# A change to a kernel

A Trainium2 kernel in Tile for eight cores. Each change is traced through the code before it is run; then its result is given, and at the end why.

## The inputs

From the reference program:

~~~python
kernel_name = 'mk_xattn_ffn_d1_seqx_r4_a95ef8'
~~~

The reference program's inputs, by name, type and shape, before any split over the cores:

~~~text
x: bfloat16 [8, 256, 512]
ctx_512: bfloat16 [8, 256, 128]
L0_ffn_gate_w: bfloat16 [512, 8]
L0_ffn_w_gate: bfloat16 [8, 512, 352]
L0_ffn_w_up: bfloat16 [8, 512, 352]
L0_ffn_w_down: bfloat16 [8, 352, 512]
L0_ffn_sw_gate: bfloat16 [512, 704]
L0_ffn_sw_up: bfloat16 [512, 704]
L0_ffn_sw_down: bfloat16 [704, 512]
~~~

## The kernel

This version passes the check below.

~~~python
import concourse.bass as bass
import concourse.tile as tile
from concourse import mybir
from concourse.masks import make_identity
from concourse.libnrt import PhysicalAddress
from concourse.replica_groups import get_dma_mask_from_physical, logical_to_physical_core_id
ACT = mybir.ActivationFunctionType
ALU = mybir.AluOpType
BF = mybir.dt.bfloat16
F32 = mybir.dt.float32
I32 = mybir.dt.int32
MESH = ("core_a", "core_b", "hbm")
def input_shard_spec():
    return {"x": (MESH, None, None), "ctx_512": (MESH, None, None)}
def route_to(arm, rank):
    first = arm.logical - arm.logical % 8
    phys = logical_to_physical_core_id(first + rank, arm.node_id_4)
    pa = PhysicalAddress.from_phys(phys)
    return pa.pnc, arm.pa.rid, get_dma_mask_from_physical(arm.pa.phys, phys)
def kernel(tc, ins, outs):
    nc = tc.nc
    x, ctx, out = ins["x"], ins["ctx_512"], outs[0]
    with (
        tc.sbuf_pool(name="wts", bufs=1) as wp,
        tc.sbuf_pool(name="const", bufs=1) as cp,
        tc.sbuf_pool(name="work", bufs=2) as sp,
        tc.sbuf_pool(name="hid", bufs=3) as hp,
        tc.psum_pool(name="ps_sc", bufs=2) as ps_sc,
        tc.psum_pool(name="ps_1", bufs=1) as ps_1,
        tc.psum_pool(name="ps_m", bufs=1) as ps_m,
    ):
        x_sb = cp.tile([128, 2, 512], BF, name="x_sb")
        nc.sync.dma_start(x_sb[:, 0, :], x[0, 0:128, :])
        ctx_sb = cp.tile([128, 2, 128], BF, name="ctx_sb")
        nc.scalar.dma_start(ctx_sb[:], ctx[0].rearrange("(p n) c -> p n c", n=2))
        nc.sync.dma_start(x_sb[:, 1, :], x[0, 128:256, :])
        gw = wp.tile([128, 4, 8], BF, name="gw")
        nc.sync.dma_start(gw[:], ins["L0_ffn_gate_w"].rearrange("(k p) e -> p k e", p=128))
        wg_s = wp.tile([128, 4, 704], BF, name="wg_s")
        wu_s = wp.tile([128, 4, 704], BF, name="wu_s")
        wd_s = wp.tile([128, 6, 512], BF, name="wd_s")
        nc.sync.dma_start(wg_s[:], ins["L0_ffn_sw_gate"].rearrange("(k p) h -> p k h", p=128))
        nc.sync.dma_start(wu_s[:], ins["L0_ffn_sw_up"].rearrange("(k p) h -> p k h", p=128))
        nc.sync.dma_start(wd_s[:, 0:5, :], ins["L0_ffn_sw_down"][0:640, :].rearrange("(t p) d -> p t d", p=128))
        nc.sync.dma_start(wd_s[0:64, 5, :], ins["L0_ffn_sw_down"][640:704, :])
        wdn = ins["L0_ffn_w_down"].rearrange("e h d -> (e h) d")
        wg_r = wp.tile([128, 4, 2816], BF, name="wg_r")
        wu_r = wp.tile([128, 4, 2816], BF, name="wu_r")
        wd_r = wp.tile([128, 22, 512], BF, name="wd_r")
        for e in range(8):
            nc.sync.dma_start(wg_r[:, :, e * 352 : (e + 1) * 352], ins["L0_ffn_w_gate"][e].rearrange("(k p) h -> p k h", p=128))
            nc.sync.dma_start(wu_r[:, :, e * 352 : (e + 1) * 352], ins["L0_ffn_w_up"][e].rearrange("(k p) h -> p k h", p=128))
            a, b = (352 * e) // 128, (352 * (e + 1)) // 128
            nc.sync.dma_start(wd_r[:, a:b, :], wdn[a * 128 : b * 128, :].rearrange("(t p) d -> p t d", p=128))
        E_T = mybir.EngineType
        with tc.manual_schedule(engines={E_T.PE, E_T.Activation, E_T.DVE, E_T.Pool}):
            _body(tc, nc, out, x_sb, ctx_sb, gw, wg_s, wu_s, wd_s, wg_r, wu_r, wd_r, cp, sp, hp, ps_sc, ps_1, ps_m)
K2_MAX = 192.0
def _body(tc, nc, out, x_sb, ctx_sb, gw, wg_s, wu_s, wd_s, wg_r, wu_r, wd_r, cp, sp, hp, ps_sc, ps_1, ps_m):
    E_T = mybir.EngineType
    jm = cp.tile([128, 128], I32, name="jm")
    nc.gpsimd.iota(jm[:], pattern=[[1, 128]], base=0, channel_multiplier=-1)
    pidx = cp.tile([128, 1], I32, name="pidx")
    nc.gpsimd.iota(pidx[:], pattern=[[0, 1]], base=0, channel_multiplier=1)
    vaug = cp.tile([128, 2, 8, 17], BF, name="vaug")
    nc.gpsimd.memset(vaug[:], 1.0)
    mhalf = cp.tile([128, 1], F32, name="mhalf")
    nc.vector.memset(mhalf[:], -0.5)
    junk = cp.tile([128, 512], BF, name="junk")
    nc.vector.memset(junk[:], 0.0)
    ones = cp.tile([128, 1], BF, name="ones")
    nc.vector.memset(ones[:], 1.0)
    ident = cp.tile([128, 128], BF, name="ident")
    nc.vector.tensor_scalar(ident[:], jm[:], 0, None, ALU.is_equal)
    podd = cp.tile([128, 1], I32, name="podd")
    nc.vector.tensor_scalar(podd[:], pidx[:], 4, 1, ALU.logical_shift_right, ALU.bitwise_and)
    msk = cp.tile([128, 2], F32, name="msk")
    nc.vector.tensor_copy(msk[:, 1:2], podd[:])
    nc.vector.tensor_scalar(msk[:, 0:1], msk[:, 1:2], -1.0, 1.0, ALU.mult, ALU.add)
    def warm(n):
        w = ps_1.tile([128, 512], F32, name="warm", tag="y")
        for _ in range(n):
            nc.tensor.matmul(w[:], lhsT=ident[:], rhs=junk[:], start=True, stop=True)
    sq = cp.tile([128, 16, 16], F32, name="sq")
    nc.scalar.activation(sq[:].rearrange("p h d -> p (h d)"), ctx_sb[:].rearrange("p n c -> p (n c)"), ACT.Square)
    kT_ps = ps_1.tile([128, 2, 128], BF, name="kT_ps", tag="sch")
    for tt in range(2):
        nc.tensor.transpose(kT_ps[:, tt, :], ctx_sb[:, tt, :], ident[:])
    kT = cp.tile([128, 2, 256], BF, name="kT")
    for p in range(2):
        nc.scalar.activation(kT[:, p, :], kT_ps[:].rearrange("p a b -> p (a b)"), ACT.Copy, scale=msk[:, p : p + 1])
    qs, qT = {}, {}
    n_st = {}
    def rstd_of(mv):
        rs = sp.tile([128, 1], F32, name="rs")
        ve = sp.tile([128, 1], F32, name="ve")
        nc.vector.tensor_scalar(ve[:], mv[:, 1:2], 1e-5, None, ALU.add)
        nc.gpsimd.tensor_tensor(rs[:], ve[:], mhalf[:], ALU.pow)
        return rs
    def stats(st):
        st6 = sp.tile([128, 6], F32, name="st6")
        nc.vector.bn_stats(st6[:], x_sb[:, st, :])
        mv = sp.tile([128, 2], F32, name="mv")
        nc.vector.bn_aggr(mv[:], st6[:])
        n_st[st] = (mv, rstd_of(mv))
    def queries(st):
        mv, rs = n_st[st]
        q = cp.tile([128, 2, 4, 8, 16], BF, name=f"q{st}")
        nc.vector.tensor_scalar(
            q[:, 0].rearrange("p g j d -> p j g d"), x_sb[:, st, :].rearrange("p (j g d) -> p j g d", j=8, g=4), mv[:, 0:1], rs[:], ALU.subtract, ALU.mult
        )
        nc.vector.tensor_copy(q[:, 1].rearrange("p g j d -> p (g j d)"), q[:, 0].rearrange("p g j d -> p (g j d)"))
        qs[st] = q
    def queries_t(st, p):
        if p == 0:
            qT[st] = cp.tile([128, 2, 512], BF, name=f"qT{st}")
        qT_ps = ps_1.tile([128, 4, 128], BF, name="qT_ps", tag="y")
        for g in range(4):
            nc.tensor.transpose(qT_ps[:, g, :], qs[st][:, p, g].rearrange("p j d -> p (j d)"), ident[:])
        nc.vector.tensor_copy(qT[st][:, p, :], qT_ps[:].rearrange("p g s -> p (g s)"))
    flag1 = cp.tile([1, 1], I32, name="flag1")
    regs = []
    def check_keys():
        k2 = sp.tile([128, 16], F32, name="k2")
        nc.vector.reduce_sum(k2[:], sq[:], axis=mybir.AxisListType.X)
        ok = sp.tile([128, 16], BF, name="ok")
        ok1 = sp.tile([128, 1], BF, name="ok1")
        nc.vector.tensor_scalar(ok[:], k2[:], K2_MAX, None, ALU.is_le, op1=ALU.add, accum_out=ok1[:])
        cnt = ps_1.tile([1, 1], F32, name="cnt", tag="sch")
        nc.tensor.matmul(cnt[:], lhsT=ok1[:], rhs=ones[:], start=True, stop=True)
        nc.scalar.activation(flag1[:], cnt[:], ACT.Copy)
    def load_flag():
        regs.append(nc.values_load(flag1[0:1, 0:1], engines=[E_T.PE, E_T.DVE], skip_runtime_bounds_check_because="only compared with a constant"))
    def shift_scores(st):
        with tc.If(regs[0] < 2048, preferred_fallthrough_block=False):
            q = qs[st]
            km = sp.tile([128, 2, 256], BF, name="km")
            on = sp.tile([128, 2], F32, name="on")
            oi = sp.tile([128, 1], I32, name="oi")
            for p in range(2):
                nc.vector.tensor_scalar(km[:, p, :], kT[:, p, :], msk[:, p : p + 1], None, ALU.mult)
                nc.vector.tensor_scalar(oi[:], pidx[:], 30, None, ALU.bitwise_and)
                nc.vector.tensor_scalar(on[:, p : p + 1], oi[:], 16 * (1 - p), None, ALU.is_equal)
                nc.vector.tensor_scalar(kT[:, p, :], km[:, p, :], on[:, p : p + 1], None, ALU.add)
            raw_ps = ps_1.tile([128, 4, 128], BF, name="raw_ps", tag="y")
            for g in range(4):
                nc.tensor.transpose(raw_ps[:, g, :], q[:, 0, g].rearrange("p j d -> p (j d)"), ident[:])
            raw = sp.tile([128, 512], BF, name="raw")
            nc.vector.tensor_copy(raw[:], raw_ps[:].rearrange("p g s -> p (g s)"))
            neg = sp.tile([128, 4, 4, 2], F32, name="neg")
            for r in range(4):
                for p in range(2):
                    sc = ps_sc.tile([128, 4, 256], F32, name="sc_t", tag="sc")
                    for g in range(4):
                        nc.tensor.matmul(
                            sc[:, g, :],
                            lhsT=raw[32 * r : 32 * r + 32, g * 128 : g * 128 + 128],
                            rhs=km[32 * r : 32 * r + 32, p, :],
                            start=True, stop=True, tile_position=(32 * r, 0),
                        )
                    nc.vector.reduce_max(neg[:, :, r, p : p + 1].rearrange("p g o -> p (g o)"), sc[:], axis=mybir.AxisListType.X, negate=True)
            hi = sp.tile([128, 4, 4, 2], BF, name="hi")
            nc.vector.tensor_copy(hi[:], neg[:])
            for p in range(2):
                q5 = q[:, p].rearrange("p g (r q) d -> p g r q d", q=2)
                nc.vector.tensor_copy(q5[:, :, :, 1 - p, 0], hi[:, :, :, p])
                nc.vector.tensor_tensor(q5[:, :, :, 1 - p, 1], neg[:, :, :, p], hi[:, :, :, p], ALU.subtract)
    Es, x1s, s6s, xTs, cbs, mvs = {}, {}, {}, {}, {}, {}
    CH = [(rr, p, tt) for rr in range(2) for p in range(2) for tt in range(2)]
    def att_init(st):
        Es[st] = cp.tile([128, 2, 8, 4, 128], BF, name=f"E{st}")
        x1s[st] = cp.tile([128, 512], F32, name=f"x1_{st}")
        s6s[st] = cp.tile([128, 4, 6], F32, name=f"st6b{st}")
    def score_mm(st, c, r2, dst):
        rr, p, tt = CH[c]
        r = rr * 2 + r2
        nc.tensor.matmul(
            dst, lhsT=kT[32 * r : 32 * r + 32, p, tt * 128 : tt * 128 + 128], rhs=qT[st][32 * r : 32 * r + 32, p, :],
            start=True, stop=True, tile_position=(32 * r, 0),
        )
    def chunk(st, c, alone=False):
        rr, p, tt = CH[c]
        Ev = Es[st][:].rearrange("p n (r q) g s -> p n r q (g s)", q=2)
        if alone:
            sc = ps_1.tile([128, 2, 512], F32, name="sch", tag="sch")
        else:
            sc = ps_sc.tile([128, 2, 512], F32, name="sc", tag="sc")
        for r2 in range(2):
            score_mm(st, c, r2, sc[:, r2, :])
        nc.scalar.activation(Ev[:, tt, rr * 2 : rr * 2 + 2, p, :], sc[:], ACT.Exp, scale=0.25)
    pvs = {}
    def pv_mm(st, rr, p):
        if p == 0:
            pvs[st] = ps_m.tile([128, 16, 17], F32, name="pv", tag="m")
        pv = pvs[st]
        for j in (4 * rr + p, 4 * rr + 2 + p):
            for g in range(4):
                for tt in range(2):
                    nc.tensor.matmul(pv[:, (j % 4) * 4 + g, :], lhsT=Es[st][:, tt, j, g, :], rhs=vaug[:, tt, j, :], start=tt == 0, stop=tt == 1)
    def att_out(st, rr, p):
        pv = pvs[st][:].rearrange("s (r q g) d -> s r q g d", r=2, q=2)[:, :, p]
        rec = sp.tile([128, 2, 4, 1], F32, name="rec")
        nc.vector.reciprocal(rec[:], pv[:, :, :, 16:17])
        at = sp.tile([128, 2, 4, 16], F32, name="at")
        nc.vector.tensor_tensor(at[:], pv[:, :, :, 0:16], rec[:].broadcast_to([128, 2, 4, 16]), ALU.mult)
        half = lambda t: t.rearrange("s (r q c) -> s r q c", r=4, q=2)[:, 2 * rr : 2 * rr + 2, p, :]
        x1v = half(x1s[st][:])
        nc.vector.tensor_tensor(x1v, at[:].rearrange("s r g d -> s r (g d)"), half(x_sb[:, st, :]), ALU.add)
        nc.vector.bn_stats(s6s[st][:, rr * 2 + p, :], x1v)
    def ln2(st):
        mv = sp.tile([128, 2], F32, name="mvb")
        nc.vector.bn_aggr(mv[:], s6s[st][:])
        mvs[st] = (mv, rstd_of(mv))
    def xt(st, pool, tag):
        mv, rs = mvs[st]
        xn = sp.tile([128, 512], BF, name="xn")
        xT_ps = pool.tile([128, 4, 128], BF, name="xT_ps", tag=tag)
        xT = cp.tile([128, 4, 128], BF, name=f"xT{st}")
        for rr in range(2):
            h = slice(rr * 256, rr * 256 + 256)
            nc.vector.tensor_scalar(xn[:, h], x1s[st][:, h], mv[:, 0:1], rs[:], ALU.subtract, ALU.mult)
            for k in (2 * rr, 2 * rr + 1):
                nc.tensor.transpose(xT_ps[:, k, :], xn[:, k * 128 : (k + 1) * 128], ident[:])
        for rr in range(2):
            nc.vector.tensor_copy(xT[:, 2 * rr : 2 * rr + 2, :], xT_ps[:, 2 * rr : 2 * rr + 2, :])
        xTs[st] = xT
    combs = {}
    def route(st, pool, tag):
        xT = xTs[st]
        lg = pool.tile([128, 8], F32, name="lg", tag=tag)
        for k in range(4):
            nc.tensor.matmul(lg[:], lhsT=xT[:, k, :], rhs=gw[:, k, :], start=k == 0, stop=k == 3)
        lgs = sp.tile([128, 8], F32, name="lgs")
        nc.vector.tensor_copy(lgs[:], lg[:])
        top = sp.tile([128, 8], F32, name="top")
        nc.vector.max(top[:], lgs[:])
        sh = sp.tile([128, 8], F32, name="sh")
        nc.vector.tensor_scalar(sh[:], lgs[:], top[:, 0:1], None, ALU.subtract)
        ex = sp.tile([128, 8], F32, name="ex")
        sm = sp.tile([128, 1], F32, name="sm")
        nc.scalar.activation(ex[:], sh[:], ACT.Exp, accum_out=sm[:])
        mk = sp.tile([128, 8], F32, name="mk")
        nc.vector.tensor_scalar(mk[:], lgs[:], top[:, 1:2], 0.5, ALU.is_ge, ALU.mult)
        rc = sp.tile([128, 1], F32, name="rc")
        nc.vector.reciprocal(rc[:], sm[:])
        comb = sp.tile([128, 8], BF, name="comb")
        nc.vector.scalar_tensor_tensor(comb[:], ex[:], rc[:], mk[:], ALU.mult, ALU.mult)
        combs[st] = comb
    def spread(st, hf):
        if hf == 0:
            cbs[st] = cp.tile([128, 8, 128], BF, name=f"cb{st}")
        cb_ps = ps_m.tile([128, 4, 128], F32, name="cb_ps", tag="m")
        for e in range(4):
            c = hf * 4 + e
            nc.tensor.matmul(cb_ps[:, e, :], lhsT=combs[st][:, c : c + 1].broadcast_to([128, 128]), rhs=ident[:], start=True, stop=True)
        nc.scalar.activation(cbs[st][:, hf * 4 : hf * 4 + 4, :], cb_ps[:], ACT.Copy)
    every = cp.tile([128, 8, 2, 512], BF, name="every")
    mine = cp.tile([128, 2, 512], BF, name="mine")
    size = lambda t: 64 if t == ("s", 5) else 128
    S_T, R_T = [("s", i) for i in range(6)], [("r", i) for i in range(22)]
    class Group:
        def __init__(self, st, tiles):
            self.st, self.tiles = st, tiles
        def up(self):
            st, grp, n = self.st, self.tiles, len(self.tiles)
            self.gu = gu = ps_sc.tile([128, 2, 4, 128], F32, name="gu", tag="sc")
            for w, (ws, wr) in enumerate(((wg_s, wg_r), (wu_s, wu_r))):
                for i, t in enumerate(grp):
                    src, m = (ws if t[0] == "s" else wr), size(t)
                    for k in range(4):
                        nc.tensor.matmul(gu[0:m, w, i, :], lhsT=src[:, k, t[1] * 128 : t[1] * 128 + m], rhs=xTs[st][:, k, :], start=k == 0, stop=k == 3)
        def act(self):
            st, grp, gu = self.st, self.tiles, self.gu
            th = hp.tile([128, 4, 128], F32, name="th")
            s1 = hp.tile([128, 4, 128], BF, name="s1")
            s2 = hp.tile([128, 4, 128], BF, name="s2")
            if st == 0:
                hh = hp.tile([128, 4, 128], BF, name="hh", bufs=4)
            else:
                hh = hp.tile([128, 4, 128], BF, name="hh1", bufs=9)
            self.hh = hh
            segs = []
            for i, t in enumerate(grp):
                key = (size(t), t[0])
                if segs and segs[-1][2] == key:
                    segs[-1][1] = i + 1
                else:
                    segs.append([i, i + 1, key])
            for a, b, (m, kind) in segs:
                nc.scalar.activation(th[0:m, a:b, :], gu[0:m, 0, a:b, :], ACT.Tanh, scale=0.5)
                nc.vector.scalar_tensor_tensor(s1[0:m, a:b, :], th[0:m, a:b, :], 1.0, gu[0:m, 0, a:b, :], ALU.add, ALU.mult)
                if kind == "s":
                    nc.vector.scalar_tensor_tensor(hh[0:m, a:b, :], s1[0:m, a:b, :], 0.5, gu[0:m, 1, a:b, :], ALU.mult, ALU.mult)
                else:
                    nc.vector.tensor_tensor(s2[0:m, a:b, :], s1[0:m, a:b, :], gu[0:m, 1, a:b, :], ALU.mult)
            rects = []
            for i, t in enumerate(grp):
                p0 = 0 if t[0] == "r" else 128
                while p0 < 128:
                    e = (t[1] * 128 + p0) // 352
                    p1 = min(128, (e + 1) * 352 - t[1] * 128, 64 if p0 == 32 else 128)
                    if rects and rects[-1][2:] == [0, 128, e] and (p0, p1) == (0, 128):
                        rects[-1][1] = i + 1
                    else:
                        rects.append([i, i + 1, p0, p1, e])
                    p0 = p1
            for a, b, p0, p1, e in rects:
                nc.vector.tensor_tensor(
                    hh[p0:p1, a:b, :], s2[p0:p1, a:b, :], cbs[st][p0:p1, e : e + 1, :].broadcast_to([p1 - p0, b - a, 128]), ALU.mult
                )
        def down(self, y, h, first, last):
            for i, t in enumerate(self.tiles):
                m = size(t)
                nc.tensor.matmul(
                    y, lhsT=self.hh[0:m, i, :], rhs=(wd_s if t[0] == "s" else wd_r)[0:m, t[1], h],
                    start=first and i == 0, stop=last and i == len(self.tiles) - 1,
                )
    def send(cc, n, st, h):
        for arm in tc.SwitchCoreId([E_T.Pool, E_T.SP]):
            rank = arm.logical % 8
            pid, rid, mask = route_to(arm, 0)
            cc.remote_dma(every[:, rank, st, h], mine[:, st, h], remote_sem=cc.sems[n], pid=pid, routing_id=rid, dma_engine_mask=mask)
            if rank == 0:
                first = arm.logical
                total = sum(
                    bin(get_dma_mask_from_physical(logical_to_physical_core_id(first + r, arm.node_id_4), arm.pa.phys)).count("1")
                    for r in range(8)
                )
                cc.wait_inc(cc.sems[n], total, acquire=[every[:, :, st, h]])
                w = h.stop - h.start
                nb = 4 if w == 512 else 8
                for b in range(0, 8, nb):
                    nc.sync.dma_start(
                        out[b : b + nb, st * 128 : st * 128 + 128, h].rearrange("b p d -> p b d"), every[:, b : b + nb, st, h]
                    )
    stats(0)
    check_keys()
    queries(0)
    load_flag()
    shift_scores(0)
    queries_t(0, 0)
    nc.gpsimd.tensor_copy(vaug[:, :, :, 0:16], ctx_sb[:].rearrange("p n (j d) -> p n j d", d=16))
    att_init(0)
    att_init(1)
    chunk(0, 0)
    chunk(0, 1)
    queries_t(0, 1)
    stats(1)
    queries(1)
    chunk(0, 2)
    shift_scores(1)
    chunk(0, 3)
    pv_mm(0, 0, 0)
    chunk(0, 4)
    queries_t(1, 0)
    chunk(0, 5)
    att_out(0, 0, 0)
    pv_mm(0, 0, 1)
    queries_t(1, 1)
    chunk(0, 6)
    att_out(0, 0, 1)
    chunk(0, 7)
    pv_mm(0, 1, 0)
    att_out(0, 1, 0)
    chunk(1, 0)
    chunk(1, 1)
    pv_mm(0, 1, 1)
    att_out(0, 1, 1)
    ln2(0)
    chunk(1, 2)
    warm(2)
    chunk(1, 3)
    warm(1)
    pv_mm(1, 0, 0)
    chunk(1, 4, True)
    xt(0, ps_1, "y")
    t0, t1 = S_T[0:5] + R_T + S_T[5:6], R_T + S_T
    g0 = [Group(0, t0[i : i + 4]) for i in range(0, 28, 4)]
    cuts = [0, 4, 8, 12, 16, 20, 24, 26, 28]
    g1 = [Group(1, t1[a:b]) for a, b in zip(cuts, cuts[1:])]
    ALL = slice(0, 512)
    with tc.collective(replica_groups=[list(range(8))], shared_outs=[every[:]], sems=3) as cc:
        def down0(i):
            g0[i].down(y0[:], ALL, i == 0, i == 6)
        route(0, ps_1, "y")
        y0 = ps_1.tile([128, 512], F32, name="y0", tag="y")
        g0[0].up()
        att_out(1, 0, 0)
        g0[0].act()
        pv_mm(1, 0, 1)
        att_out(1, 0, 1)
        chunk(1, 5, True)
        g0[1].up()
        spread(0, 0)
        g0[1].act()
        chunk(1, 6, True)
        g0[2].up()
        down0(0)
        spread(0, 1)
        g0[2].act()
        chunk(1, 7, True)
        g0[3].up()
        pv_mm(1, 1, 0)
        down0(1)
        g0[3].act()
        att_out(1, 1, 0)
        g0[4].up()
        pv_mm(1, 1, 1)
        down0(2)
        g0[4].act()
        att_out(1, 1, 1)
        ln2(1)
        g0[5].up()
        down0(3)
        xt(1, ps_m, "m")
        g0[5].act()
        g0[6].up()
        down0(4)
        route(1, ps_m, "m")
        g0[6].act()
        g1[0].up()
        down0(5)
        spread(1, 0)
        g1[0].act()
        g1[1].up()
        down0(6)
        spread(1, 1)
        nc.vector.tensor_tensor(mine[:, 0, :], y0[:], x1s[0][:], ALU.add)
        g1[1].act()
        send(cc, 0, 0, ALL)
        A, B = slice(0, 256), slice(256, 512)
        ya = ps_1.tile([128, 512], F32, name="ya", tag="y")
        yb = ps_1.tile([128, 512], F32, name="yb", tag="sch")
        n = len(g1)
        def downa(i):
            g1[i].down(ya[:, 0:256], A, i == 0, i == n - 1)
        def downb(i):
            g1[i].down(yb[:, 0:256], B, i == 0, i == n - 1)
        for i in range(2, n):
            g1[i].up()
            g1[i].act()
            downa(i - 2)
        downa(n - 2)
        for i in range(0, 4):
            downb(i)
        downa(n - 1)
        nc.vector.tensor_tensor(mine[:, 1, A], ya[:, 0:256], x1s[1][:, A], ALU.add)
        send(cc, 1, 1, A)
        for i in range(4, n):
            downb(i)
        nc.vector.tensor_tensor(mine[:, 1, B], yb[:, 0:256], x1s[1][:, B], ALU.add)
        send(cc, 2, 1, B)
~~~

## The check

Each version is built for the chip and then run in the instruction-level simulator with its race detector on. The run must end, and the outputs must be finite and agree with the reference within bounds. A version can fail by a data race, a semaphore race, a deadlock, NaN or inf, wrong values, a read of memory that it has not written, or a refusal by the build. The simulator fills memory that was never written with NaN and refuses most reads of bytes that still belong to an earlier tile. Tile gives a tile its slot at its first write; tiles of one tag take their slots in the order in which the code first writes them, while other ready work may be reordered; a deadlock over slots is found when the kernel is built.

## Change 1, to the kernel above

~~~diff
--- before.py
+++ after.py
@@ -62,6 +62,8 @@
     nc.gpsimd.iota(jm[:], pattern=[[1, 128]], base=0, channel_multiplier=-1)
     pidx = cp.tile([128, 1], I32, name="pidx")
     nc.gpsimd.iota(pidx[:], pattern=[[0, 1]], base=0, channel_multiplier=1)
+    jidx = cp.tile([128, 8], I32, name="jidx")
+    nc.gpsimd.iota(jidx[:], pattern=[[1, 8]], base=0, channel_multiplier=0)
     vaug = cp.tile([128, 2, 8, 17], BF, name="vaug")
     nc.gpsimd.memset(vaug[:], 1.0)
     mhalf = cp.tile([128, 1], F32, name="mhalf")
@@ -72,11 +74,10 @@
     nc.vector.memset(ones[:], 1.0)
     ident = cp.tile([128, 128], BF, name="ident")
     nc.vector.tensor_scalar(ident[:], jm[:], 0, None, ALU.is_equal)
-    podd = cp.tile([128, 1], I32, name="podd")
-    nc.vector.tensor_scalar(podd[:], pidx[:], 4, 1, ALU.logical_shift_right, ALU.bitwise_and)
-    msk = cp.tile([128, 2], F32, name="msk")
-    nc.vector.tensor_copy(msk[:, 1:2], podd[:])
-    nc.vector.tensor_scalar(msk[:, 0:1], msk[:, 1:2], -1.0, 1.0, ALU.mult, ALU.add)
+    hidx = cp.tile([128, 1], I32, name="hidx")
+    nc.vector.tensor_scalar(hidx[:], pidx[:], 4, None, ALU.logical_shift_right)
+    msk = cp.tile([128, 8], F32, name="msk")
+    nc.vector.tensor_tensor(msk[:], hidx[:].broadcast_to([128, 8]), jidx[:], ALU.is_equal)
     def warm(n):
         w = ps_1.tile([128, 512], F32, name="warm", tag="y")
         for _ in range(n):
@@ -86,9 +87,11 @@
     kT_ps = ps_1.tile([128, 2, 128], BF, name="kT_ps", tag="sch")
     for tt in range(2):
         nc.tensor.transpose(kT_ps[:, tt, :], ctx_sb[:, tt, :], ident[:])
-    kT = cp.tile([128, 2, 256], BF, name="kT")
-    for p in range(2):
-        nc.scalar.activation(kT[:, p, :], kT_ps[:].rearrange("p a b -> p (a b)"), ACT.Copy, scale=msk[:, p : p + 1])
+    kT = cp.tile([128, 8, 256], BF, name="kT")
+    def keys(js):
+        for j in js:
+            nc.scalar.activation(kT[:, j, :], kT_ps[:].rearrange("p a b -> p (a b)"), ACT.Copy, scale=msk[:, j : j + 1])
+    keys((0, 2))
     qs, qT = {}, {}
     n_st = {}
     def rstd_of(mv):
@@ -111,13 +114,17 @@
         )
         nc.vector.tensor_copy(q[:, 1].rearrange("p g j d -> p (g j d)"), q[:, 0].rearrange("p g j d -> p (g j d)"))
         qs[st] = q
+    qps = {}
     def queries_t(st, p):
+        qps[st, p] = ps_1.tile([128, 4, 128], BF, name="qT_ps", tag="y")
+        transposes(qps[st, p], qs[st], p)
+    def transposes(dst, q, p):
+        for g in range(4):
+            nc.tensor.transpose(dst[:, g, :], q[:, p, g].rearrange("p j d -> p (j d)"), ident[:])
+    def queries_e(st, p):
         if p == 0:
             qT[st] = cp.tile([128, 2, 512], BF, name=f"qT{st}")
-        qT_ps = ps_1.tile([128, 4, 128], BF, name="qT_ps", tag="y")
-        for g in range(4):
-            nc.tensor.transpose(qT_ps[:, g, :], qs[st][:, p, g].rearrange("p j d -> p (j d)"), ident[:])
-        nc.vector.tensor_copy(qT[st][:, p, :], qT_ps[:].rearrange("p g s -> p (g s)"))
+        nc.vector.tensor_copy(qT[st][:, p, :], qps[st, p][:].rearrange("p g s -> p (g s)"))
     flag1 = cp.tile([1, 1], I32, name="flag1")
     regs = []
     def check_keys():
@@ -126,7 +133,7 @@
         ok = sp.tile([128, 16], BF, name="ok")
         ok1 = sp.tile([128, 1], BF, name="ok1")
         nc.vector.tensor_scalar(ok[:], k2[:], K2_MAX, None, ALU.is_le, op1=ALU.add, accum_out=ok1[:])
-        cnt = ps_1.tile([1, 1], F32, name="cnt", tag="sch")
+        cnt = ps_m.tile([1, 1], F32, name="cnt", tag="m")
         nc.tensor.matmul(cnt[:], lhsT=ok1[:], rhs=ones[:], start=True, stop=True)
         nc.scalar.activation(flag1[:], cnt[:], ACT.Copy)
     def load_flag():
@@ -134,50 +141,35 @@
     def shift_scores(st):
         with tc.If(regs[0] < 2048, preferred_fallthrough_block=False):
             q = qs[st]
-            km = sp.tile([128, 2, 256], BF, name="km")
-            on = sp.tile([128, 2], F32, name="on")
+            raw = sp.tile([128, 512], BF, name="raw")
+            nc.vector.tensor_copy(raw[:], qps[st, 0][:].rearrange("p g s -> p (g s)"))
+            km = sp.tile([128, 256], BF, name="km")
+            on = sp.tile([128, 1], F32, name="on")
             oi = sp.tile([128, 1], I32, name="oi")
-            for p in range(2):
-                nc.vector.tensor_scalar(km[:, p, :], kT[:, p, :], msk[:, p : p + 1], None, ALU.mult)
-                nc.vector.tensor_scalar(oi[:], pidx[:], 30, None, ALU.bitwise_and)
-                nc.vector.tensor_scalar(on[:, p : p + 1], oi[:], 16 * (1 - p), None, ALU.is_equal)
-                nc.vector.tensor_scalar(kT[:, p, :], km[:, p, :], on[:, p : p + 1], None, ALU.add)
-            raw_ps = ps_1.tile([128, 4, 128], BF, name="raw_ps", tag="y")
-            for g in range(4):
-                nc.tensor.transpose(raw_ps[:, g, :], q[:, 0, g].rearrange("p j d -> p (j d)"), ident[:])
-            raw = sp.tile([128, 512], BF, name="raw")
-            nc.vector.tensor_copy(raw[:], raw_ps[:].rearrange("p g s -> p (g s)"))
-            neg = sp.tile([128, 4, 4, 2], F32, name="neg")
-            for r in range(4):
-                for p in range(2):
-                    sc = ps_sc.tile([128, 4, 256], F32, name="sc_t", tag="sc")
-                    for g in range(4):
-                        nc.tensor.matmul(
-                            sc[:, g, :],
-                            lhsT=raw[32 * r : 32 * r + 32, g * 128 : g * 128 + 128],
-                            rhs=km[32 * r : 32 * r + 32, p, :],
-                            start=True, stop=True, tile_position=(32 * r, 0),
-                        )
-                    nc.vector.reduce_max(neg[:, :, r, p : p + 1].rearrange("p g o -> p (g o)"), sc[:], axis=mybir.AxisListType.X, negate=True)
-            hi = sp.tile([128, 4, 4, 2], BF, name="hi")
+            neg = sp.tile([128, 4, 8], F32, name="neg")
+            nc.vector.tensor_scalar(oi[:], pidx[:], -2, None, ALU.bitwise_and)
+            for j in range(8):
+                nc.vector.tensor_scalar(km[:], kT[:, j, :], msk[:, j : j + 1], None, ALU.mult)
+                nc.vector.tensor_scalar(on[:], oi[:], 16 * (j ^ 1), None, ALU.is_equal)
+                nc.vector.tensor_scalar(kT[:, j, :], km[:], on[:], None, ALU.add)
+                sc = ps_sc.tile([128, 4, 256], F32, name="sc_t", tag="sc")
+                for g in range(4):
+                    nc.tensor.matmul(sc[:, g, :], lhsT=raw[:, g * 128 : g * 128 + 128], rhs=km[:], start=True, stop=True)
+                nc.vector.reduce_max(neg[:, :, j], sc[:], axis=mybir.AxisListType.X, negate=True)
+            hi = sp.tile([128, 4, 8], BF, name="hi")
             nc.vector.tensor_copy(hi[:], neg[:])
             for p in range(2):
-                q5 = q[:, p].rearrange("p g (r q) d -> p g r q d", q=2)
-                nc.vector.tensor_copy(q5[:, :, :, 1 - p, 0], hi[:, :, :, p])
-                nc.vector.tensor_tensor(q5[:, :, :, 1 - p, 1], neg[:, :, :, p], hi[:, :, :, p], ALU.subtract)
+                for i in range(4):
+                    j = 2 * i + p
+                    nc.vector.tensor_copy(q[:, p, :, j ^ 1, 0], hi[:, :, j])
+                    nc.vector.tensor_tensor(q[:, p, :, j ^ 1, 1], neg[:, :, j], hi[:, :, j], ALU.subtract)
+            transposes(qps[st, 0], q, 0)
     Es, x1s, s6s, xTs, cbs, mvs = {}, {}, {}, {}, {}, {}
     CH = [(rr, p, tt) for rr in range(2) for p in range(2) for tt in range(2)]
     def att_init(st):
         Es[st] = cp.tile([128, 2, 8, 4, 128], BF, name=f"E{st}")
         x1s[st] = cp.tile([128, 512], F32, name=f"x1_{st}")
         s6s[st] = cp.tile([128, 4, 6], F32, name=f"st6b{st}")
-    def score_mm(st, c, r2, dst):
-        rr, p, tt = CH[c]
-        r = rr * 2 + r2
-        nc.tensor.matmul(
-            dst, lhsT=kT[32 * r : 32 * r + 32, p, tt * 128 : tt * 128 + 128], rhs=qT[st][32 * r : 32 * r + 32, p, :],
-            start=True, stop=True, tile_position=(32 * r, 0),
-        )
     def chunk(st, c, alone=False):
         rr, p, tt = CH[c]
         Ev = Es[st][:].rearrange("p n (r q) g s -> p n r q (g s)", q=2)
@@ -186,7 +178,8 @@
         else:
             sc = ps_sc.tile([128, 2, 512], F32, name="sc", tag="sc")
         for r2 in range(2):
-            score_mm(st, c, r2, sc[:, r2, :])
+            j = 4 * rr + 2 * r2 + p
+            nc.tensor.matmul(sc[:, r2, :], lhsT=kT[:, j, tt * 128 : tt * 128 + 128], rhs=qT[st][:, p, :], start=True, stop=True)
         nc.scalar.activation(Ev[:, tt, rr * 2 : rr * 2 + 2, p, :], sc[:], ACT.Exp, scale=0.25)
     pvs = {}
     def pv_mm(st, rr, p):
@@ -336,27 +329,32 @@
     stats(0)
     check_keys()
     queries(0)
+    queries_t(0, 0)
     load_flag()
+    keys((1, 3, 4, 6, 5, 7))
     shift_scores(0)
-    queries_t(0, 0)
+    queries_e(0, 0)
     nc.gpsimd.tensor_copy(vaug[:, :, :, 0:16], ctx_sb[:].rearrange("p n (j d) -> p n j d", d=16))
     att_init(0)
     att_init(1)
     chunk(0, 0)
+    queries_t(0, 1)
     chunk(0, 1)
-    queries_t(0, 1)
+    queries_e(0, 1)
     stats(1)
     queries(1)
+    queries_t(1, 0)
     chunk(0, 2)
-    shift_scores(1)
     chunk(0, 3)
     pv_mm(0, 0, 0)
     chunk(0, 4)
-    queries_t(1, 0)
+    shift_scores(1)
+    queries_e(1, 0)
+    att_out(0, 0, 0)
     chunk(0, 5)
-    att_out(0, 0, 0)
     pv_mm(0, 0, 1)
     queries_t(1, 1)
+    queries_e(1, 1)
     chunk(0, 6)
     att_out(0, 0, 1)
     chunk(0, 7)
@@ -368,12 +366,10 @@
     att_out(0, 1, 1)
     ln2(0)
     chunk(1, 2)
-    warm(2)
     chunk(1, 3)
-    warm(1)
+    xt(0, ps_1, "y")
     pv_mm(1, 0, 0)
     chunk(1, 4, True)
-    xt(0, ps_1, "y")
     t0, t1 = S_T[0:5] + R_T + S_T[5:6], R_T + S_T
     g0 = [Group(0, t0[i : i + 4]) for i in range(0, 28, 4)]
     cuts = [0, 4, 8, 12, 16, 20, 24, 26, 28]
@@ -440,9 +436,11 @@
             g1[i].up()
             g1[i].act()
             downa(i - 2)
+            if i >= n - 2:
+                downb(i - n + 2)
         downa(n - 2)
-        for i in range(0, 4):
-            downb(i)
+        downb(2)
+        downb(3)
         downa(n - 1)
         nc.vector.tensor_tensor(mine[:, 1, A], ya[:, 0:256], x1s[1][:, A], ALU.add)
         send(cc, 1, 1, A)
~~~

### Trace

1. The diff, hunk by hunk.
- `jidx` [128,8] I32: a new Pool iota.
- `hidx` and an 8-column `msk` replace `podd` and the 2-column one.
- `kT` grows to [128,8,256], written by `keys(js)` on ACT from `kT_ps` (tag "sch").
- `queries_t` splits into PE transposes into `qps[st, p]` (tag "y") and the DVE copy `queries_e`.
- `cnt` moves from "sch" to `ps_m` tag "m".
- `shift_scores` is rewritten per head j with K=128.
- `chunk` uses full-K matmuls, and `score_mm` goes.
- The call order changes, the `warm` calls go, `xt(0)` comes earlier, and `downb(0..3)` are partly interleaved.

2. Masks. `hidx` is `pidx >> 4`, so partition 0 gives 0, 37 gives 2 and 127 gives 7. `jidx` holds 0..7 in every partition. `msk[:, j]` is therefore 1.0 exactly on partitions 16j..16j+15. Both inputs are [128,8] I32 in SBUF starting at partition 0, so the unequal-quadrant hazard does not arise. All 8 columns of `msk` are written before the first `scale=msk[:, j : j + 1]`, an F32 [128,1] pointer.

3. Is every `kT[:, j]` written before it is read? `keys((0, 2))` and `keys((1, 3, 4, 6, 5, 7))` cover 0..7, and both are issued before `shift_scores(0)` and `chunk(0, 0)`. Each call writes all 128 partitions and 256 columns, with zeros outside the head. No NaN can enter the K=128 contraction, since `qT[st][:, p, :]` is also full.

4. Head indexing in `chunk`: `j = 4 * rr + 2 * r2 + p`. For c=0 (0,0,0), j=0,2. For c=3 (0,1,1), j=1,3 with tt=1. For c=7 (1,1,1), j=5,7. The destination `Ev[:, tt, rr*2 : rr*2+2, p, :]` has heads 2(2rr+r2)+p, the same j. The old code used row block r=2rr+r2 with parity mask p, which is also head 2r+p. Output `sc[:, r2, :]` is 512 F32, one bank per matmul. With no `tile_position`, the row-tile collision is gone too.

5. Tag "sch", one buffer: the order is `kT_ps`, `sch` of chunks (1,4) to (1,7), then `yb`. Could `kT_ps`, now alive until the second `keys` call, block `cnt`? ACT would reach `flag1` before the later keys, so a shared slot would have been a cycle. The line `cnt = ps_m.tile(..., tag="m")` removes it. In "m", `cnt` is read by the `flag1` activation, and `pv` follows much later.

6. Tag "y", one buffer: `qps[0,0]`, `qps[0,1]`, `qps[1,0]`, `qps[1,1]`, `xT_ps`, `lg`, `y0`, `ya`. `queries_t(0, 1)` needs `queries_e(0, 0)`, issued before it. `queries_t(1, 0)` follows `queries_e(0, 1)`. `queries_t(1, 1)` follows `queries_e(1, 0)`. `xt(0, ps_1, "y")` follows `queries_e(1, 1)`. At each point the freeing DVE copy precedes in program order and waits only on earlier PE work, so no cycle closes. PSUM banks stay at 4 ("sc") + 1 ("y") + 2 ("sch") + 1 ("m") = 8.

7. Start-up across engines. ACT: Square, keys 0 and 2, `flag1`, remaining keys. PE: the kT transposes, `cnt`, then the q0 transposes. DVE: `stats(0)`, k2 and ok1, then `queries(0)` after the Pool `pow`. `cnt` needs ok1, which needs `sq` from ACT; Square stands before the keys. Each wait points to earlier work.

8. The shift branch, if taken. `raw` copies `qps[st, 0]` before it is overwritten, from an unmodified `q[:, 0]`. For j=0: km keeps partitions 0..15, `on` selects pidx & -2 = 16, that is partitions 16 and 17, and `kT[:, 0]` becomes km+on. The query writes go to `q[:, p, :, j ^ 1, 0]` and `1`; for j=0, p=0 that is head 1, dims 0 and 1, partitions 16 and 17 after transposing. For j=7, head 6, partitions 96 and 97, in copy p=1. Copy p is only used with heads of parity p, whose own rows stay intact, since j^1 has the other parity. So the added term is hi + (neg − hi), the negated maximum.

9. Does the second `shift_scores(1)` spoil `kT`? km = kT·msk zeroes the ones in head j^1, and the same ones are put back, so chunks (0,5) to (0,7) see equal values. Reusing one `km` in the loop orders DVE's rewrite after PE's read by a tracked dependency. `transposes(qps[st, 0], q, 0)` rewrites the tile before `queries_e(st, 0)`; copy 1 is transposed after the branch for both st. The branch contains only PE and DVE instructions, matching `engines=[E_T.PE, E_T.DVE]`.

10. Is `-2` legal as a `bitwise_and` immediate? The Trainium skill's page on DVE scalar operands says that a bit-vector immediate is a raw 32-bit pattern; 0xFFFFFFFE clears bit 0. How the builder packs a negative integer is not printed, so a small doubt stays. `reduce_max` from [128,4,256] to `neg[:, :, j]` has matching shape [128,4], and its one input is PSUM, as allowed. Two 256-column groups in each `sc_t` bank complete singly, so `start=True` costs no data.

11. `xt(0)` earlier: `ln2(0)` and every `att_out(0, ...)` precede it, so `x1s[0]`, mean and rstd exist. Moving `att_out(0, 0, 0)` before `chunk(0, 5)` keeps it after `pv_mm(0, 0, 0)` and before `pv_mm(0, 0, 1)`. Removing `warm` leaves `junk` written and unread, which no access depends on.

12. Tail, n=8. At i=6: up, act, `downa(4)`, `downb(0)`. At i=7: `downa(5)`, `downb(1)`. Then `downa(6)`, `downb(2)`, `downb(3)`, `downa(7)`, later `downb(4..7)`. Each index runs once, and `start` falls on `downb(0)`. `ya` and `yb` lie in different banks ("y" and "sch"), so the PSUM page's rule on two open groups in one bank is not touched. `hh1` has 9 buffers for 8 groups, so holding all of them cannot block. `yb`'s predecessor, `chunk(1, 7, True)`, was drained by its Exp long before.

13. Space: `kT` adds 3 KiB and `km` gives back 1 KiB over two buffers. The weights are 85,056 bytes, const about 80,000, hid 25,600 and work under 9,000, so about 199,000 of about 212,800. It fits with more than 5 KiB to spare.

14. Weighing. The riskiest new access is the long-lived `qps[1, 0]`, held in the single "y" slot across chunks (0,2) to (0,4) and rewritten in the branch; it closes because `queries_e(1, 0)` comes before `queries_t(1, 1)`, and no other "y" tile is first written between. The remaining doubts are the negative immediate and the conditional rewrite of a PSUM tile. The forecast is that the version builds, ends and agrees with the reference.

Verdict before the run: it passes the check (chance of passing: 83 in 100).

### Result

The version passed the check.

## Why change 1 passed

A near version deadlocked:

~~~text
concourse.bass_interp.DeadlockException: Deadlock detected!
Tile cnt_202 (needed by I-203, InstMatmult from kernel.py::137) is waiting for a slot of tag 'sch' of pool 'ps_1' (bufs=1); all of that tag's slots are held by kT_ps_180.
If the tiles on a line above must be live at the same time, raise bufs= for their tag or give some of them another tag.
Core 0, ins I-204, InstActivation from kernel.py::138 deadlocked waiting for instruction I-203, InstMatmult from kernel.py::137 to complete in instruction I-204
Core 0, ins I-209, InstMatmult from kernel.py::123 deadlocked waiting for instruction I-203, InstMatmult from kernel.py::137 to start in instruction I-209
[cut]
~~~

From that version to this one:

~~~diff
--- before.py
+++ after.py
@@ -134,5 +134,5 @@
         ok1 = sp.tile([128, 1], BF, name="ok1")
         nc.vector.tensor_scalar(ok[:], k2[:], K2_MAX, None, ALU.is_le, op1=ALU.add, accum_out=ok1[:])
-        cnt = ps_1.tile([1, 1], F32, name="cnt", tag="sch")
+        cnt = ps_m.tile([1, 1], F32, name="cnt", tag="m")
         nc.tensor.matmul(cnt[:], lhsT=ok1[:], rhs=ones[:], start=True, stop=True)
         nc.scalar.activation(flag1[:], cnt[:], ACT.Copy)
~~~

The place most easily broken is the single "sch" slot. Change 1 splits the key copies. `keys((0, 2))` runs at once, but `keys((1, 3, 4, 6, 5, 7))` comes after `load_flag()`, so `kT_ps` stays live past `check_keys()`.

With `cnt` in that slot, its first write needs the slot from `kT_ps`. That needs the later copies on ScalarE, and those stand behind `nc.scalar.activation(flag1[:], cnt[:], ACT.Copy)`, which needs `cnt`. The near version shows this cycle. `cnt_202` waits for "a slot of tag 'sch' of pool 'ps_1' (bufs=1)" held by `kT_ps_180`, I-204, the activation, waits for the matmul I-203 to complete, and I-209, another PE instruction, waits for it to start.

The deciding line is `cnt = ps_m.tile([1, 1], F32, name="cnt", tag="m")`. Tag "m" is empty then, and its next tile, `pv`, comes well after the flag activation.

In the original kernel `cnt` used "sch" too. It was protected because both copies of `kT_ps` stood before `check_keys()` in ScalarE's order.

The rule comes from the message and the code: a one-slot tag must not need a release that stands, on an engine whose order `tc.manual_schedule` fixes, behind a reader of the tile that is waiting.

On a chip. No chip run of this version is shown, and a pass in the simulator leaves that open.

The trace in hindsight. The forecast was right. Step 5 decided it: it asked whether the longer life of `kT_ps` blocks `cnt`, followed ScalarE's order to a cycle, and closed it with the move to tag "m", which is what the near version's message shows. Step 7 supports it with the start-up order.

Step 4 is false where it says "the row-tile collision is gone too". The old `score_mm` calls wrote `sc[:, r2, :]`, 512 F32 or one 2 KiB bank for each row tile, so that pair had no shared bank to collide in.

The pass settles that the build accepts the immediate `-2`. It does not show whether the shift branch was taken, so its values stay not run as far as the print shows.

To carry over. When a change delays the last read of a tile in a one-slot tag, find the next tile of that tag and check that its reader does not stand ahead of the delayed read on the same engine, where `tc.manual_schedule` fixes that engine's order.
